# A change to a kernel

A Trainium2 kernel in Tile for eight cores. Each change is traced through the code before it is run; then its result is given, and at the end why.

## The inputs

From the reference program:

~~~python
kernel_name = 'mk_seq_postln_d1_jaxref_r2_72dee5'
_drawn_inputs = setup_float32
def setup_float32(seed: int=0):
    np.random.seed(seed)
    _w = jnp.asarray
    def _L0_attn_setup():
        import jax, jax.numpy as jnp
        import numpy as np
        D_MODEL = 512
        NUM_HEADS = 16
        B, S = (1, 2048)
        key = jax.random.key(0)
        kx, kq, kk, kv, ko = jax.random.split(key, 5)
        std = (1.0 / D_MODEL) ** 0.5
        def trunc(k):
            return std * jax.random.truncated_normal(k, -3.0, 3.0, (D_MODEL, D_MODEL), dtype=jnp.float32)
        return {'x': jax.random.normal(kx, (B, S, D_MODEL), dtype=jnp.float32), 'W_Q': trunc(kq), 'W_K': trunc(kk), 'W_V': trunc(kv), 'W_O': trunc(ko)}
    _L0_attn_in = _L0_attn_setup()
    def _L0_ffn_setup():
        import jax, jax.numpy as jnp
        import numpy as np
        B, S, D, E = (2, 1024, 512, 8)
        key = jax.random.key(0)
        ks = jax.random.split(key, 5)
        x = jax.random.normal(ks[0], (B, S, D), dtype=jnp.float32)
        router_w = jax.random.normal(ks[1], (E, D), dtype=jnp.float32) * 0.02
        router_b = jnp.zeros((E,), dtype=jnp.float32)
        expert_w = jax.random.normal(ks[2], (E, D, D), dtype=jnp.float32) * 0.02
        expert_b = jnp.zeros((E, D), dtype=jnp.float32)
        return {'x': x, 'router_w': router_w, 'router_b': router_b, 'expert_w': expert_w, 'expert_b': expert_b}
    _L0_ffn_in = _L0_ffn_setup()
    _d = {'L0_attn_x': _L0_attn_in['x'], 'L0_attn_W_Q': _L0_attn_in['W_Q'], 'L0_attn_W_K': _L0_attn_in['W_K'], 'L0_attn_W_V': _L0_attn_in['W_V'], 'L0_attn_W_O': _L0_attn_in['W_O'], 'L0_ffn_router_w': _L0_ffn_in['router_w'], 'L0_ffn_router_b': _L0_ffn_in['router_b'], 'L0_ffn_expert_w': _L0_ffn_in['expert_w'], 'L0_ffn_expert_b': _L0_ffn_in['expert_b']}
    _x0 = _d['L0_attn_x']
    _d['L0_attn_x'] = jax.random.normal(jax.random.fold_in(jax.random.key(0), 1), (8, 1024, 512), dtype=_x0.dtype)
    del _x0
    return _d
def setup_float32(seed=0):
    import zlib
    import numpy as np
    out = dict(_drawn_inputs(seed))
    spreads = {'L0_ffn_router_b': (0.0, 0.1), 'L0_ffn_expert_b': (0.0, 0.347)}
    factors = {}
    for name, (base, spread) in spreads.items():
        noise = np.random.default_rng([zlib.crc32(name.encode()), seed]).standard_normal(out[name].shape)
        drawn = base * np.exp(spread * noise) if base else spread * noise
        out[name] = jnp.asarray(drawn.astype(out[name].dtype))
    for name, factor in factors.items():
        out[name] = (out[name] * factor).astype(out[name].dtype)
    return out
def setup_inputs():
    return {k: jnp.asarray(v).astype(jnp.bfloat16) for k, v in setup_float32(0).items()}
~~~

## The kernel

This version passes the check below.

~~~python
from collections import deque
from contextlib import ExitStack
from concourse import mybir
import concourse.bass as bass
from concourse.libnrt import ArmIdentity
from concourse.replica_groups import get_dma_mask_from_physical
ALL = ("core_a", "core_b", "hbm")
def input_shard_spec():
    return {
        "L0_attn_x": (ALL, None, None),
        "L0_ffn_expert_w": (ALL, None, None),
    }
GROUPS = [(0, 1, 2, 3), (4, 5, 6)]
GOF = {t: g for g, ts in enumerate(GROUPS) for t in ts}
NGS = [len(ts) + 7 for ts in GROUPS]
NG = max(NGS)
PER = [2.4, 1.4, 1.4, 1.8, 1.8]
BLOCKS = [(0, 256), (256, 256), (512, 256), (768, 128), (896, 128)]
BY_LOGICAL = {a.logical: a for a in (ArmIdentity(k, n=128) for k in range(128))}
def mask_to_0(arm, r):
    base = arm.logical - arm.logical % 8
    return get_dma_mask_from_physical(int(BY_LOGICAL[base + r]), int(BY_LOGICAL[base]))
def kernel(tc, ins, outs):
    nc = tc.nc
    bf = mybir.dt.bfloat16
    f32 = mybir.dt.float32
    ACT = mybir.ActivationFunctionType
    ALU = mybir.AluOpType
    AX = mybir.AxisListType
    out = outs[0]
    x = ins["L0_attn_x"].rearrange("b s d -> (b s) d")
    W = [ins["L0_attn_W_" + c] for c in "QKVO"]
    rw, rb = ins["L0_ffn_router_w"], ins["L0_ffn_router_b"]
    ew, eb = ins["L0_ffn_expert_w"], ins["L0_ffn_expert_b"]
    NT = 8
    groups = [list(range(8))]
    with ExitStack() as st:
        cst = st.enter_context(tc.sbuf_pool(name="cst", bufs=1))
        wk = st.enter_context(tc.sbuf_pool(name="wk", bufs=2))
        xgp = st.enter_context(tc.sbuf_pool(name="xgp", bufs=1))
        pp = st.enter_context(tc.sbuf_pool(name="pp", bufs=3))
        ps_s = st.enter_context(tc.psum_pool(name="ps_s", bufs=5))
        ps_m = st.enter_context(tc.psum_pool(name="ps_m", bufs=3))
        dr = st.enter_context(tc.tile_pool(name="dr", bufs=1, space=bass.MemoryType.DRAM))
        ident = cst.tile([128, 128], bf, name="ident")
        ones = cst.tile([128, 128], bf, name="ones")
        desc = cst.tile([128, 8], f32, name="desc")
        mhalf = cst.tile([128, 1], f32, name="mhalf")
        i32 = mybir.dt.int32
        trii = cst.tile([128, 128], bf, name="trii")
        tri = cst.tile([128, 128], bf, name="tri")
        thr = cst.tile([128, 8, 4], f32, name="thr")
        low = cst.tile([128, 8, 8], f32, name="low")
        tix = cst.tile([128, NG, 8], f32, name="tix")
        ohall = cst.tile([128, NT, 8], bf, name="ohall")
        wall = cst.tile([128, NT], f32, name="wall")
        ohpad = cst.tile([128, 2, 128], bf, name="ohpad")
        ebp = cst.tile([128, 512], bf, name="ebp")
        rbb = cst.tile([128, 8], bf, name="rbb")
        xn = cst.tile([128, NT, 512], bf, name="xn")
        wn = cst.tile([128, 4, 4, 512], bf, name="wn")
        en = cst.tile([128, 4, 512], bf, name="en")
        xv = x.rearrange("(t p) d -> p t d", p=128)
        def wv(i):
            return W[i].rearrange("(t p) d -> p t d", p=128)
        nc.sync.dma_start(out=xn[:, 0:2], in_=xv[:, 0:2])
        nc.scalar.dma_start(out=wn[:, 0], in_=wv(0))
        nc.sync.dma_start(out=wn[:, 1], in_=wv(1))
        nc.scalar.dma_start(out=wn[:, 2], in_=wv(2))
        nc.sync.dma_start(out=xn[:, 2:NT], in_=xv[:, 2:NT])
        nc.sync.dma_start(out=wn[:, 3], in_=wv(3))
        nc.sync.dma_start(out=en[:], in_=ew[0].rearrange("(t p) d -> p t d", p=128))
        rwn = cst.tile([8, 512], bf, name="rwn")
        nc.sync.dma_start(out=rwn[:], in_=rw[:, :])
        nc.vector.memset(ebp[:], 0.0)
        nc.sync.dma_start(out=ebp[0:8, :], in_=eb[:, :])
        nc.sync.dma_start(out=rbb[:], in_=rb[:].unsqueeze(0).to_broadcast([128, 8]))
        zer = cst.tile([128, 512], bf, name="zer")
        nc.vector.memset(zer[:], 0.0)
        nc.vector.memset(ones[:], 1.0)
        nc.vector.memset(mhalf[:], -0.5)
        nc.gpsimd.affine_select(out=ident[:], in_=ones[:], pattern=[[-1, 128]], compare_op=ALU.is_equal, fill=0.0, base=0, channel_multiplier=1)
        nc.vector.memset(ohpad[:], 0.0)
        nc.gpsimd.affine_select(out=tri[:], in_=ones[:], pattern=[[1, 128]], compare_op=ALU.is_gt, fill=0.0, base=0, channel_multiplier=-1)
        nc.gpsimd.affine_select(out=trii[:], in_=ones[:], pattern=[[1, 128]], compare_op=ALU.is_ge, fill=0.0, base=0, channel_multiplier=-1)
        nc.vector.memset(low[:], 1.0)
        nc.gpsimd.affine_select(out=low[:], in_=low[:], pattern=[[1, 8], [-1, 8]], compare_op=ALU.is_gt, fill=0.0, base=0, channel_multiplier=0)
        nc.gpsimd.iota(thr[:], pattern=[[0, 8], [128, 4]], base=0, channel_multiplier=0, allow_small_or_imprecise_dtypes=True)
        nc.gpsimd.iota(tix[:], pattern=[[1, NG], [0, 8]], base=0, channel_multiplier=0, allow_small_or_imprecise_dtypes=True)
        nc.gpsimd.iota(desc[:], pattern=[[-1, 8]], base=8, channel_multiplier=0, allow_small_or_imprecise_dtypes=True)
        xT = cst.tile([128, 4, 1024], bf, name="xT")
        wT = cst.tile([128, 4, 4, 512], bf, name="wT")
        eT = cst.tile([128, 4, 512], bf, name="eT")
        eTall = cst.tile([128, 8, 2048], bf, name="eTall")
        rwT = cst.tile([128, 4, 8], bf, name="rwT")
        QK = cst.tile([128, 4, 2, 1024], bf, name="QK")
        V = cst.tile([128, NT, 16, 33], bf, name="V")
        nc.vector.memset(V[:, :, :, 32:33], 1.0)
        rcall = cst.tile([128, NT, 16], f32, name="rcall")
        x1 = cst.tile([128, NT, 512], bf, name="x1")
        gat = [dr.tile([8, 128, 512], bf, name=f"gat{t}")[:].rearrange("r p f -> p r f") for t in range(3)]
        gat += [wn[:, 0:2].rearrange("p a b f -> p (a b) f"), wn[:, 2:4].rearrange("p a b f -> p (a b) f")]
        gat += [cst.tile([128, 8, 512], bf, name=f"gat{t}")[:] for t in range(5, 8)]
        xs = [dr.tile([n * 128, 512], bf, name=f"xs{g}") for g, n in enumerate(NGS)]
        ys = [dr.tile([n * 128, 512], bf, name=f"ys{g}") for g, n in enumerate(NGS)]
        yg = xn
        sloti = cst.tile([128, NT], i32, name="sloti")
        tei = [cst.tile([128, n], i32, name=f"tei{g}") for g, n in enumerate(NGS)]
        evac = [0]
        def copy_alt(o, i):
            evac[0] += 1
            if evac[0] % 2:
                nc.vector.tensor_copy(o, i)
            else:
                nc.scalar.copy(o, i)
        def transpose4(dst, srcs, cp):
            p = ps_m.tile([128, 4, 128], bf, name="tp", tag="m")
            for j, s in enumerate(srcs):
                nc.tensor.transpose(p[:, j], s, ident[:])
            cp(dst, p[:])
        def do_xT(t, cp):
            transpose4(xT[:, :, t * 128:(t + 1) * 128], [xn[:, t, c * 128:(c + 1) * 128] for c in range(4)], cp)
        def do_wT(i, c, cp):
            transpose4(wT[:, i, c].rearrange("p (t o) -> p t o", t=4), [wn[:, i, t, c * 128:(c + 1) * 128] for t in range(4)], cp)
        def do_qk(hg, t0, n, cp):
            for i0 in range(0, n, 256):
                pq = ps_m.tile([128, 2, 256], f32, name="pq", tag="m")
                ts = slice(t0 + i0, t0 + i0 + 256)
                for i in range(2):
                    for c in range(4):
                        nc.tensor.matmul(pq[:, i], wT[:, i, c, hg * 128:(hg + 1) * 128], xT[:, c, ts], start=c == 0, stop=c == 3)
                cp(QK[:, hg, :, ts], pq[:])
        def do_v(t, cp):
            pv = ps_m.tile([128, 512], f32, name="pv", tag="m")
            for c in range(4):
                nc.tensor.matmul(pv[:], xT[:, c, t * 128:(t + 1) * 128], wT[:, 2, c], start=c == 0, stop=c == 3)
            cp(V[:, t, :, 0:32], pv[:].rearrange("p (h d) -> p h d", h=16))
        vcp = nc.vector.tensor_copy
        st.enter_context(tc.manual_schedule(engines={mybir.EngineType.PE, mybir.EngineType.SP}))
        for t in range(2):
            do_xT(t, copy_alt)
        for i in range(2):
            for c in range(4):
                do_wT(i, c, copy_alt)
        for hg in range(4):
            do_qk(hg, 0, 256, vcp)
        for c in range(4):
            do_wT(2, c, copy_alt)
        for t in range(2):
            do_v(t, vcp)
        with tc.collective(replica_groups=groups, shared_outs=[eTall[:]] + gat, sems=NT + 1) as cc:
            def expert_bcast():
                inc = cc.remote_dma_broadcast_einops(eTall[:], eT[:].rearrange("p c o -> p (c o)"), remote_sem=cc.sems[NT], repeat="R p f -> S p R f")
                cc.wait_inc(cc.sems[NT], inc, acquire=[eTall[:]])
            def do_eT(c):
                transpose4(eT[:, c].rearrange("p (t o) -> p t o", t=4), [en[:, t, c * 128:(c + 1) * 128] for t in range(4)], vcp)
            def do_rwT():
                p = ps_m.tile([128, 4, 8], bf, name="tpr", tag="m")
                for c in range(4):
                    nc.tensor.transpose(p[:, c], rwn[:, c * 128:(c + 1) * 128], ident[0:8, 0:8])
                vcp(rwT[:], p[:])
            def layernorm(dst, h):
                st6 = wk.tile([128, 6], f32, name="st6")
                mv = wk.tile([128, 2], f32, name="mv")
                rs = wk.tile([128, 1], f32, name="rs")
                nc.vector.bn_stats(st6[:], h)
                nc.vector.bn_aggr(mv[:], st6[:])
                nc.vector.tensor_scalar_add(rs[:], mv[:, 1:2], 1e-5)
                nc.gpsimd.tensor_tensor(rs[:], rs[:], mhalf[:], op=ALU.pow)
                nc.vector.tensor_scalar(dst, h, mv[:, 0:1], rs[:], op0=ALU.subtract, op1=ALU.mult)
            yns = {}
            state = {"tail": False}
            def post_yT(t):
                yT = wk.tile([128, 4, 128], bf, name="yT")
                transpose4(yT[:], [yns[t][:, c * 128:(c + 1) * 128] for c in range(4)], vcp)
                state[t] = dict(yT=yT)
            def post_o(t):
                yT = state[t]["yT"]
                po = ps_m.tile([128, 512], f32, name="po", tag="m")
                for c in range(4):
                    nc.tensor.matmul(po[:], yT[:, c], wT[:, 3, c], start=c == 0, stop=c == 3)
                h = wk.tile([128, 512], f32, name="h")
                nc.vector.tensor_add(h[:], po[:], xn[:, t])
                layernorm(x1[:, t], h[:])
            def post_x1T(t):
                x1T = wk.tile([128, 4, 128], bf, name="x1T", bufs=3)
                transpose4(x1T[:], [x1[:, t, c * 128:(c + 1) * 128] for c in range(4)], vcp)
                state[t]["x1T"] = x1T
            def post_router(t):
                x1T = state[t]["x1T"]
                pl = ps_m.tile([128, 8], f32, name="pl", tag="m")
                for c in range(4):
                    nc.tensor.matmul(pl[:], x1T[:, c], rwT[:, c], start=c == 0, stop=c == 3)
                lg = wk.tile([128, 8], f32, name="lg")
                lmax = wk.tile([128, 1], f32, name="lmax")
                nlm = wk.tile([128, 1], f32, name="nlm")
                ex = wk.tile([128, 8], f32, name="ex")
                sm = wk.tile([128, 1], f32, name="sm")
                oh = wk.tile([128, 8], f32, name="oh", bufs=3)
                m2 = wk.tile([128, 1], f32, name="m2")
                nc.vector.tensor_add(lg[:], pl[:], rbb[:])
                nc.vector.reduce_max(lmax[:], lg[:], axis=AX.X)
                nc.vector.tensor_scalar_mul(nlm[:], lmax[:], -1.0)
                nc.scalar.activation(ex[:], lg[:], ACT.Exp, bias=nlm[:], accum_out=sm[:])
                nc.vector.scalar_tensor_tensor(oh[:], lg[:], lmax[:], desc[:], op0=ALU.is_ge, op1=ALU.mult)
                nc.vector.reduce_max(m2[:], oh[:], axis=AX.X)
                if t in GOF:
                    nc.vector.tensor_scalar(ohall[:, t], oh[:], m2[:], None, op0=ALU.is_equal)
                else:
                    nc.vector.tensor_scalar(oh[:], oh[:], m2[:], None, op0=ALU.is_equal)
                nc.vector.reciprocal(wall[:, t:t + 1], sm[:])
                state[t].update(oh=oh)
            def post_ohT(t):
                op = ohpad[:, t % 2]
                nc.vector.tensor_copy(op[:, 0:8], ohall[:, t] if t in GOF else state[t]["oh"][:])
                pt = ps_m.tile([128, 128], bf, name="pt", tag="m")
                nc.tensor.transpose(pt[:], op, ident[:])
                ohT = wk.tile([128, 128], bf, name="ohT", bufs=7)
                vcp(ohT[:], pt[:])
                state[t]["ohT"] = ohT
            def post_bias(t):
                ohT = state[t]["ohT"]
                acc = wk.tile([128, 512], f32, name="acc")
                pb = ps_m.tile([128, 512], f32, name="pb", tag="m")
                nc.tensor.matmul(pb[:], ohT[:], ebp[:], start=True, stop=True)
                if t in GOF:
                    nc.vector.tensor_add(acc[:], pb[:], yg[:, t])
                else:
                    vcp(acc[:], pb[:])
                state[t]["acc"] = acc
            def post_expert(t, e):
                x1T, acc, oh = state[t]["x1T"], state[t]["acc"], state[t]["oh"]
                pe = ps_s.tile([128, 512], f32, name="s") if t == 7 else ps_m.tile([128, 512], f32, name="pe", tag="m")
                for c in range(4):
                    nc.tensor.matmul(pe[:], x1T[:, c], eTall[:, e, c * 512:(c + 1) * 512], start=c == 0, stop=c == 3)
                nc.vector.scalar_tensor_tensor(acc[:], pe[:], oh[:, e:e + 1], acc[:], op0=ALU.mult, op1=ALU.add)
            def post_final(t):
                ot = wk.tile([128, 512], bf, name="ot")
                h2 = wk.tile([128, 512], f32, name="h")
                nc.vector.scalar_tensor_tensor(h2[:], state[t]["acc"][:], wall[:, t:t + 1], x1[:, t], op0=ALU.mult, op1=ALU.add)
                layernorm(ot[:], h2[:])
                for arm in tc.SwitchCoreId([mybir.EngineType.Pool], n=128):
                    r = arm.logical % 8
                    if r == 0:
                        cc.wait_inc(cc.sems[t], sum(mask_to_0(arm, k).bit_count() for k in range(1, 8)), acquire=[gat[t][:, 1:8]])
                    else:
                        to = BY_LOGICAL[arm.logical - r]
                        cc.remote_dma(gat[t][:, r], ot[:], remote_sem=cc.sems[t], pid=to.pa.pnc, routing_id=arm.pa.rid, dma_engine_mask=mask_to_0(arm, r))
                state["ot", t] = ot
            def post_store(t):
                for arm in tc.SwitchCoreId([mybir.EngineType.SP], n=128):
                    if arm.logical % 8 == 0:
                        nc.sync.dma_start(out=out[0, t * 128:t * 128 + 128, :], in_=state["ot", t][:])
                        nc.sync.dma_start(out=out[1:8, t * 128:t * 128 + 128, :].rearrange("r p f -> p r f"), in_=gat[t][:, 1:8])
            def dispatch(g):
                ts = GROUPS[g]
                n, ng = len(ts), NGS[g]
                a, b = ts[0], ts[-1] + 1
                cum = ps_m.tile([128, n + 1, 8], f32, name="cum", tag="m")
                for t in range(n + 1):
                    if t < n:
                        nc.tensor.matmul(cum[:, t], tri[:], ohall[:, a + t], start=t == 0, stop=True, skip_group_check=True)
                    for u in range(t):
                        nc.tensor.matmul(cum[:, t], ones[:], ohall[:, a + u], start=False, stop=t == n and u == n - 1, skip_group_check=True)
                cnt = wk.tile([128, 8, 4], f32, name="cnt", bufs=1)
                T = wk.tile([128, 8], f32, name="T", bufs=1)
                S8 = wk.tile([128, 8, 8], f32, name="S8", bufs=1)
                S = wk.tile([128, 8], f32, name="S", bufs=1)
                En = wk.tile([128, 8], f32, name="En", bufs=1)
                S128 = wk.tile([128, 8], f32, name="S128", bufs=1)
                sl = wk.tile([128, 4, 8], f32, name="sl", bufs=1)
                slot = wk.tile([128, 4], f32, name="slot", bufs=1)
                ti = wk.tile([128, NG, 8], f32, name="ti", bufs=1)
                te = wk.tile([128, NG], f32, name="te", bufs=1)
                nc.vector.tensor_tensor(cnt[:], cum[:, n].unsqueeze(2).to_broadcast([128, 8, 4]), thr[:], op=ALU.is_gt)
                nc.vector.tensor_reduce(T[:], cnt[:], axis=AX.X, op=ALU.add)
                nc.vector.tensor_tensor(S8[:], T[:].unsqueeze(1).to_broadcast([128, 8, 8]), low[:], op=ALU.mult)
                nc.vector.tensor_reduce(S[:], S8[:], axis=AX.X, op=ALU.add)
                nc.vector.tensor_scalar_mul(S128[:], S[:], 128.0)
                nc.vector.tensor_tensor(sl[:, 0:n], cum[:, 0:n], S128[:].unsqueeze(1).to_broadcast([128, n, 8]), op=ALU.add)
                nc.vector.tensor_tensor(sl[:, 0:n], sl[:, 0:n], ohall[:, a:b], op=ALU.mult)
                nc.vector.tensor_reduce(slot[:, 0:n], sl[:, 0:n], axis=AX.X, op=ALU.add)
                nc.vector.tensor_copy(sloti[:, a:b], slot[:, 0:n])
                sc = []
                for t in ts:
                    i = nc.gpsimd.indirect_dma_start(out=xs[g][:, :], out_offset=bass.IndirectOffsetOnAxis(ap=sloti[:, t:t + 1], axis=0), in_=x1[:, t], in_offset=None)
                    for k in sc:
                        tc.declare_no_dep(i.ins, k.ins, reason="the scatters write distinct rows")
                    sc.append(i)
                state["sc", g] = sc
                nc.vector.tensor_add(En[:], S[:], T[:])
                nc.vector.tensor_tensor(ti[:, 0:ng], En[:].unsqueeze(1).to_broadcast([128, ng, 8]), tix[:, 0:ng], op=ALU.is_le)
                nc.vector.tensor_reduce(te[:, 0:ng], ti[:, 0:ng], axis=AX.X, op=ALU.add)
                nc.vector.tensor_scalar_min(te[:, 0:ng], te[:, 0:ng], 7.0)
                nc.vector.tensor_copy(tei[g][:], te[:, 0:ng])
            def gload(g):
                xg = xgp.tile([128, NG, 512], bf, name="xg")
                ng = NGS[g]
                ld = nc.sync.dma_start(out=xg[:, 0:ng], in_=xs[g][:, :].rearrange("(i p) d -> p i d", p=128))
                for k in state["sc", g]:
                    tc.add_manual_dep(ld.ins, k.ins.name, mybir.DependencyInfo(mybir.DependencyClass.Sync, mybir.DependencyReason.DATA), reason="reads the scattered rows")
                state["xg", g] = xg
            def gregs(g):
                _, state["regs", g] = nc.values_load_multi_w_load_instructions(
                    tei[g][0:1, :], engines=(mybir.EngineType.PE,), min_val=0, max_val=7,
                    skip_runtime_bounds_check_because="a count of expert ends clamped to 7")
            def gx(g, i):
                xgT = wk.tile([128, 4, 128], bf, name="xgT", bufs=2)
                transpose4(xgT[:], [state["xg", g][:, i, c * 128:(c + 1) * 128] for c in range(4)], vcp)
                state["g", g, i] = xgT
            def gm(g, i):
                xgT = state["g", g, i]
                r = state["regs", g][i]
                pe = ps_m.tile([128, 512], f32, name="pe", tag="m")
                for c in range(4):
                    nc.tensor.matmul(pe[:], xgT[:, c], eTall[:, bass.ds(r, 1), c * 512:(c + 1) * 512].rearrange("p a f -> p (a f)"), start=c == 0, stop=c == 3)
                ysb = wk.tile([128, 512], bf, name="ysb", bufs=3)
                nc.scalar.copy(ysb[:], pe[:])
                nc.scalar.dma_start(out=ys[g][i * 128:(i + 1) * 128, :], in_=ysb[:])
            def combine(g):
                for t in GROUPS[g]:
                    nc.gpsimd.indirect_dma_start(out=yg[:, t], out_offset=None, in_=ys[g][:, :], in_offset=bass.IndirectOffsetOnAxis(ap=sloti[:, t:t + 1], axis=0))
            def zero_xs():
                for g, n in enumerate(NGS):
                    nc.sync.dma_start(out=xs[g][:, :].rearrange("(i p) d -> p i d", p=128), in_=zer[:].unsqueeze(1).to_broadcast([128, n, 512]))
            def item(cost, f, *a):
                return cost, lambda: f(*a)
            def l_proj(q0, nq):
                ts = range(q0 // 128, (q0 + nq) // 128)
                return ([item(0.3, do_xT, t, vcp) for t in ts] + [item(1.05, do_qk, hg, q0, nq, copy_alt if q0 < 768 else vcp) for hg in range(4)]
                        + [item(1.05, do_v, t, vcp) for t in ts])
            def l_post(q0, nq):
                ts = range(q0 // 128, (q0 + nq) // 128)
                return ([item(0.3, post_yT, t) for t in ts] + [item(1.05, post_o, t) for t in ts]
                        + [item(0.3, post_x1T, t) for t in ts] + [item(0.2, post_router, t) for t in ts])
            def l_ohT(q0, nq):
                return [item(0.07, post_ohT, t) for t in range(q0 // 128, (q0 + nq) // 128)]
            def l_group(g):
                r = [item(0.5, gregs, g), item(0, gload, g), item(0.3, gx, g, 0)]
                for i in range(NGS[g]):
                    if i + 1 < NGS[g]:
                        r.append(item(0.3, gx, g, i + 1))
                    r.append(item(1.05, gm, g, i))
                return r
            def l_out(ts):
                r = []
                for t in ts:
                    r.append(item(0.35, post_bias, t))
                    if t not in GOF:
                        r += [item(1.05, post_expert, t, e) for e in range(8)]
                    r.append(item(0, post_final, t))
                    r.append(item(0, post_store, t))
                return r
            def merge(a, b):
                r, i = [], 0
                for k, v in enumerate(b):
                    r.append(v)
                    while i < len(a) and (i + 1) * len(b) <= (k + 1) * len(a):
                        r.append(a[i])
                        i += 1
                return r + a[i:]
            fill = deque()
            lazy = []
            clk = [0.0, 0.0]
            def lazily(delay, items):
                lazy.extend((clk[0] + delay, c, f) for c, f in items)
            def consume(budget):
                while budget > 0:
                    late = next((v for v in lazy if v[0] <= clk[0]), None)
                    if late and (clk[1] < 0 or not fill):
                        lazy.remove(late)
                        _, c, f = late
                        clk[1] += c
                    elif fill:
                        c, f = fill.popleft()
                        clk[1] = -0.7
                    else:
                        return
                    f()
                    budget -= c
                    clk[0] += c
            def start(g):
                dispatch(g)
                lazily(12, l_group(g) + [item(0, finish, g)])
            def finish(g):
                combine(g)
                lazily(8, l_out(GROUPS[g]))
            def av(q0, nq, hg, yp, kts, Ps, last):
                nkt, nqt = (q0 + nq) // 128, nq // 128
                for i, kt in enumerate(kts):
                    o0 = max(0, kt * 128 - q0)
                    for h in range(4):
                        for a in range(o0 // 128, nqt):
                            nc.tensor.matmul(yp[:, a, h], Ps[:, h, i * nq + a * 128 - o0:i * nq + a * 128 - o0 + 128], V[:, kt, hg * 4 + h],
                                             start=kt == 0 and h == 0 and a == 0, stop=kt == nkt - 1 or (a == 0 and nqt == 2 and kt == nkt - 2), skip_group_check=True)
                if last:
                    t0 = q0 // 128
                    rc = rcall[:, t0:t0 + nqt, hg * 4:hg * 4 + 4].unsqueeze(3)
                    nc.vector.reciprocal(rc, yp[:, :, :, 32:33])
                    for a in range(nqt):
                        nc.vector.tensor_tensor(yns[t0 + a][:, hg * 128:(hg + 1) * 128].rearrange("p (h d) -> p h d", h=4), yp[:, a, :, 0:32],
                                                rcall[:, t0 + a, hg * 4:hg * 4 + 4].unsqueeze(2).to_broadcast([128, 4, 32]), op=ALU.mult)
            pend = None
            for bi, (q0, nq) in enumerate(BLOCKS):
                kpu = 512 // nq
                nkt = (q0 + nq) // 128
                nqt = nq // 128
                if bi == 0:
                    fill.extend(l_proj(256, 256) + [item(0.3, do_wT, 3, c, vcp) for c in range(4)] + [item(0.3, do_rwT), item(0, zero_xs)])
                elif bi < 3:
                    fill.extend(l_proj(256 * (bi + 1), 256))
                def after_first(bi=bi):
                    posts, ohTs = l_post(*BLOCKS[bi - 1]), l_ohT(*BLOCKS[bi - 1])
                    if bi == 1:
                        fresh = merge(posts, list(fill)) + ohTs + [item(0.3, do_eT, c) for c in range(4)] + [item(0, expert_bcast)]
                    elif bi == 2:
                        fresh = merge(posts + [item(0.5, start, 0)], list(fill)) + ohTs
                    elif bi == 3:
                        fresh = posts + ohTs
                    else:
                        fresh = posts + [item(0.5, start, 1)] + ohTs
                    fill.clear()
                    fill.extend(fresh)
                per = PER[bi]
                for a in range(nqt):
                    yns[q0 // 128 + a] = wk.tile([128, 512], bf, name="yn", bufs=4)
                for hg in range(4):
                    yp = None
                    for k0 in range(0, nkt, kpu):
                        kts = list(range(k0, min(nkt, k0 + kpu)))
                        ss = []
                        for h in range(4):
                            s = ps_s.tile([128, 512], f32, name="s")
                            ss.append(s)
                        n = 0
                        for i, kt in enumerate(kts):
                            o0 = max(0, kt * 128 - q0)
                            n = i * nq + nq - o0
                            for h in range(4):
                                r = h * 32
                                nc.tensor.matmul(ss[h][:, i * nq:n], QK[r:r + 32, hg, 1, kt * 128:(kt + 1) * 128],
                                                 QK[r:r + 32, hg, 0, q0 + o0:q0 + nq], start=True, stop=True, tile_position=(r, 0))
                        Ps = pp.tile([128, 4, 512], bf, name="P")
                        for h in range(4):
                            nc.scalar.activation(Ps[:, h, 0:n], ss[h][:, 0:n], ACT.Exp, scale=float(32 ** -0.5))
                        for i, kt in enumerate(kts):
                            if kt * 128 >= q0:
                                v = Ps[:, :, i * nq:i * nq + 128]
                                if i == 1 and nq == 256:
                                    nc.gpsimd.affine_select(out=v, in_=v, pattern=[[0, 4], [1, 128]], compare_op=ALU.is_ge, fill=0.0, base=0, channel_multiplier=-1)
                                else:
                                    nc.vector.tensor_tensor(v, v, trii[:].unsqueeze(1).to_broadcast([128, 4, 128]), op=ALU.mult)
                        clk[0] += 1.0
                        consume(per)
                        if pend is not None:
                            av(*pend)
                        if bi and hg == 0 and k0 == 0:
                            after_first()
                        if yp is None:
                            yp = ps_m.tile([128, nqt, 4, 33], f32, name="yp", tag="m")
                        pend = (q0, nq, hg, yp, kts, Ps, kts[-1] == nkt - 1)
                while bi < 4 and fill:
                    consume(0.1)
            av(*pend)
            state["tail"] = True
            fill.extend(l_post(*BLOCKS[4]) + l_ohT(*BLOCKS[4]) + [item(0, lambda: lazily(0, l_out((7,))))])
            while fill or lazy:
                c = clk[0]
                consume(1.0)
                clk[0] = max(clk[0], c + 1.0)
~~~

## The check

Each version is built for the chip and then run in the instruction-level simulator with its race detector on. The run must end, and the outputs must be finite and agree with the reference within bounds. A version can fail by a data race, a semaphore race, a deadlock, NaN or inf, wrong values, a read of memory that it has not written, or a refusal by the build. The simulator fills memory that was never written with NaN and refuses most reads of bytes that still belong to an earlier tile. Tile gives a tile its slot at its first write; tiles of one tag take their slots in the order in which the code first writes them, while other ready work may be reordered; a deadlock over slots is found when the kernel is built.

## Change 1, to the kernel above

~~~diff
--- before.py
+++ after.py
@@ -14,7 +14,7 @@
 GOF = {t: g for g, ts in enumerate(GROUPS) for t in ts}
 NGS = [len(ts) + 7 for ts in GROUPS]
 NG = max(NGS)
-PER = [2.4, 1.4, 1.4, 1.8, 1.8]
+PER = [2.4, 1.4, 1.4, 1.3, 1.4]
 BLOCKS = [(0, 256), (256, 256), (512, 256), (768, 128), (896, 128)]
 BY_LOGICAL = {a.logical: a for a in (ArmIdentity(k, n=128) for k in range(128))}
 def mask_to_0(arm, r):
@@ -215,7 +215,7 @@
                 nc.vector.tensor_copy(op[:, 0:8], ohall[:, t] if t in GOF else state[t]["oh"][:])
                 pt = ps_m.tile([128, 128], bf, name="pt", tag="m")
                 nc.tensor.transpose(pt[:], op, ident[:])
-                ohT = wk.tile([128, 128], bf, name="ohT", bufs=7)
+                ohT = wk.tile([128, 128], bf, name="ohT", bufs=8)
                 vcp(ohT[:], pt[:])
                 state[t]["ohT"] = ohT
             def post_bias(t):
@@ -373,7 +373,7 @@
                         clk[1] += c
                     elif fill:
                         c, f = fill.popleft()
-                        clk[1] = -0.7
+                        clk[1] = -1.3 if bi < 4 else -2.4
                     else:
                         return
                     f()
~~~

### Trace

1. The diff, in order.
- `PER` entries 3 and 4 go from 1.8 to 1.3 and 1.4. This is the trace-time budget of `consume(per)` in blocks 3 and 4; no buffer is named.
- Tag `ohT` in `wk` goes from 7 to 8 slots of [128,128] bf16.
- `clk[1]` after a fill item goes from -0.7 to `-1.3 if bi < 4 else -2.4`, so more lazy items run per fill item. The order of PE and SP work moves, and with it tags `m`, `acc`, `xgT`, `xg`, `ot` and `ohT`.

2. Is `bi` bound inside `consume`? `for bi, (q0, nq) in enumerate(BLOCKS)` assigns it in `kernel`, and `consume` is a closure of `kernel`, first called inside that loop. After the loop `bi` is 4. The name is bound at every call.

3. Can smaller budgets lose fill items? `after_first` does `fill.clear()`, and for `bi` 3 and 4 the cleared list is not merged. Before each of them `while bi < 4 and fill: consume(0.1)` has emptied `fill`, block 3 included, and neither block 3 nor 4 extends it before `after_first`. Nothing is lost.

4. Block 4 by hand: nkt=8, kpu=4, so 2 units by 4 head groups is 8 calls, 7 of them after `after_first`: 7 × 1.4 = 9.8. Fill holds yT 0.3, o 1.05, x1T 0.3, router 0.2, start 0.5, ohT 0.07, which is 2.42. With late lazy items, each fill item may be followed by 2.4 or more, so six can want over 16. `start(1)` and `post_ohT(6)` may therefore slip past the loop. The tail uses `fill.extend`, so they stay ahead of tile 7's posts, and `while fill or lazy` advances `clk[0]` by at least 1 each trip, so it ends.

5. Can a lazy item run before its state exists? `post_bias(6)` needs `state[6]["ohT"]`. It comes after start(1)+12, ten group trips (about 14 of cost) and +8; `post_ohT(6)` is the next fill item after `start`, at most about 3.5 of lazy cost later. For group 0, ohT(2) and ohT(3) follow `start(0)` in block 2, whose fill is drained at its end; `l_out` is due about 35 after the start, against about 23 for the whole block. `post_bias(7)` is queued by the lambda behind ohT(7). No key is missing.

6. Does a later ohT wait on an earlier bias? With the delay, ohT(7) may precede `post_bias(0)` on PE. Eight slots for tiles 0..7 means no reuse at all. That suspicion closes with the second hunk.

7. Can the two groups mix? `next(v for v in lazy if v[0] <= clk[0])` takes the first due item; group 0 is appended and due before group 1. So `gx(0,10)` precedes `gload(1)`, and the single `xg` slot is free in order. In `xgT`, gx0, gx1, gm0, gx2, gm1 keeps two live; the last trip gx10, gm9, gm10 is the same.

8. `acc` has two slots. `l_out((7,))` is due at once; `l_out(GROUPS[0])` may become due midway and stand earlier in the list. Then acc(7) is held while acc(0), acc(1) and so on pass. Each group-0 acc is released by `post_final` without further PE work, and one free slot is enough. Would strict rotation put acc(1) on acc(7)'s slot? Slots come from a free pool, so the released one serves. `pe` for t=7 uses tag `s`, unused by scores in the tail, so it needs no `m` slot.

9. `m` has three slots: `yp` holds one across items, and every other user is evacuated by its own item. At a head-group change `av(*pend)` with `last` comes before the new `yp`. `ot`: `post_final` and `post_store` are neighbours at cost 0, so no other final can enter between them.

10. Cross-core: each tile has its own `cc.sems[t]`, and senders do not wait for core 0's output order. `expert_bcast` stays in block 1's drained list. `yg[:, t]` overwrites `xn[:, t]` only in `combine`, after `post_o(t)`; Tile tracks the pair.

11. Space: constants about 154,000 bytes, `wk` 32,500, `xg` 11,264, `P` 12,288, near 210,000. The Trainium skill's SBUF page gives about 208 KiB (212,992) usable. The added slot is 256 bytes, leaving under 3 KB.

12. Weighing: no operand or semaphore count changes, only trace order and one slot. The riskiest new order is ohT(7) before bias(0), closed by `bufs=8`; next is acc(7) held beside group 0's acc, closed by the remaining slot. A pass is forecast, with a slot deadlock as the residual risk.

Verdict before the run: it passes the check (chance of passing: 86 in 100).

### Result

The version passed the check.

## Why change 1 passed

A near version deadlocked:

~~~text
concourse.bass_interp.DeadlockException: Deadlock detected!
Tile ohT_2776 (needed by I-2777, InstTensorCopy from kernel.py::219) is waiting for a slot of tag 'ohT' (without tag= or offset=, a tile's tag is its name) of pool 'wk' (bufs=7); all of that tag's slots are held by ohT_1419, ohT_1424, ohT_2135, ohT_2171, ohT_2676, ohT_898, ohT_903.
If the tiles on a line above must be live at the same time, raise bufs= for their tag or give some of them another tag.
Core 0, ins I-2780, InstMatmult from kernel.py::225 deadlocked waiting for instruction I-2777, InstTensorCopy from kernel.py::219 to complete in instruction I-2780
[cut]
~~~

From that version to this one:

~~~diff
--- before.py
+++ after.py
@@ -15,5 +15,5 @@
 NGS = [len(ts) + 7 for ts in GROUPS]
 NG = max(NGS)
-PER = [2.4, 1.4, 1.4, 1.2, 1.3]
+PER = [2.4, 1.4, 1.4, 1.3, 1.4]
 BLOCKS = [(0, 256), (256, 256), (512, 256), (768, 128), (896, 128)]
 BY_LOGICAL = {a.logical: a for a in (ArmIdentity(k, n=128) for k in range(128))}
@@ -216,5 +216,5 @@
                 pt = ps_m.tile([128, 128], bf, name="pt", tag="m")
                 nc.tensor.transpose(pt[:], op, ident[:])
-                ohT = wk.tile([128, 128], bf, name="ohT", bufs=7)
+                ohT = wk.tile([128, 128], bf, name="ohT", bufs=8)
                 vcp(ohT[:], pt[:])
                 state[t]["ohT"] = ohT
@@ -374,5 +374,5 @@
                     elif fill:
                         c, f = fill.popleft()
-                        clk[1] = -0.7
+                        clk[1] = -1.3 if bi < 4 else -2.4
                     else:
                         return
~~~

The easiest place to break is tag `ohT`. Each tile is written by `vcp(ohT[:], pt[:])` in `post_ohT(t)` and last read by the `ohT[:]`, `ebp[:]` matmul in `post_bias(t)`, which comes from the `lazy` list for all eight tiles, with no delay for tile 7. PE order is the trace order, fixed by `manual_schedule`.

The near version shows the danger. The copy I-2777 waits for a slot of `ohT` with `bufs=7`, seven tiles hold them all, and I-2780, the matmul of `post_bias`, waits for that copy. Eight `ohT` tiles exist, so the seven holders are likely tiles 0 to 6 and the new one tile 7. PE stood at `post_bias(7)` while every earlier bias lay behind it, and only those reads could free a slot.

Smaller `PER` entries push lazy work into the tail, where `lazily(0, l_out((7,)))` is due at once while `l_out(GROUPS[0])` still waits for its delay of 8 after `finish`. The original kernel, with 1.8 and 1.8, likely traced an earlier bias first.

Now `bufs=8` gives each of the eight tiles its own slot, so the copy waits for no release in any order. The rule is Tile's slot rule, seen in the message. The other two hunks only move order; whether they alone would suffice with seven slots is not run.

On a chip. No chip run of this version is shown, and a pass in the simulator leaves that open.

The trace in hindsight. The forecast was right. Step 6 decided it: ohT(7) may precede `post_bias(0)`, and eight slots for tiles 0 to 7 leave no reuse. The near version's message shows that reuse blocked, with `post_bias(7)` ahead of every earlier bias on PE.

The recount agrees: fill 2.42, budget 9.8, group 1 cost 14.0, group 0 output due about 35.35 after its start at the earliest, and space about 209,600 bytes before padding.

The pass settles the doubt left in steps 8 and 12: `acc` with two slots does not deadlock in this order. Step 8 leaned on free-pool slot allocation rather than on a trace of that interleaving, and step 5's due times were estimates, of which the build shows only that no key was missing.

To carry over. When a change to trace-time budgets can move a tile's last reader behind a newer tile's reader on a hand-ordered engine, count the tiles of that tag that can be live together against `bufs`.
